# Bias rows of the first message layer, the GRU gates and the two relational layers moved into one resident float32r tensor of rounded and residual parts, with setup scratch placed in x1

A Trainium2 kernel in raw Bass, reviewed for correctness before it was run.

## The reference

~~~python
import numpy as np
import jax
import jax.numpy as jnp
def _softmax(x, axis=-1):
    return jax.nn.softmax(x, axis=axis)
def _gelu(x):
    return jax.nn.gelu(x, approximate=True)
def _silu(x):
    return jax.nn.silu(x)
def _sigmoid(x):
    return jax.nn.sigmoid(x)
def _layernorm(x, axis=-1, eps=1e-05):
    m = jnp.mean(x, axis=axis, keepdims=True)
    v = jnp.var(x, axis=axis, keepdims=True)
    return (x - m) / jnp.sqrt(v + eps)
def _scatter_add(tgt, idx, src, axis=0):
    return tgt.at[idx].add(src)
def _segment_sum(src, seg, n):
    return jax.ops.segment_sum(src, seg, n)
kernel_name = 'mk_gnn_resnorm_d2_gnn_r16_7bb477'
def setup_inputs(seed: int=0):
    np.random.seed(seed)
    _w = jnp.asarray
    def _rec_inputs():
        import jax
        import jax.numpy as jnp
        _gk = jax.random.key(seed)
        x = -8.776e-05 + 1 * jax.random.normal(jax.random.fold_in(_gk, 1), (625, 512), jnp.float32)
        src = jax.random.randint(jax.random.fold_in(_gk, 2), (10000,), 0, 625, jnp.int32)
        dst = jax.random.randint(jax.random.fold_in(_gk, 3), (10000,), 0, 625, jnp.int32)
        _o = jnp.argsort(dst, stable=True)
        src = src[_o]
        dst = dst[_o]
        edge_attr_128 = 0.000283511 + 1.00007 * jax.random.normal(jax.random.fold_in(_gk, 11), (10000, 128), jnp.float32)
        edge_type_2 = jax.random.randint(jax.random.fold_in(_gk, 13), (10000,), 0, 2, jnp.int32)
        return (x, src, dst, edge_attr_128, edge_type_2)
    x, src, dst, edge_attr_128, edge_type_2 = _rec_inputs()
    def _L0_gnn_setup():
        import jax, jax.numpy as jnp
        import numpy as np
        N, E = (625, 9375)
        HD, ED = (512, 128)
        BN_EPS = 1e-05
        key = jax.random.key(seed)
        ks = jax.random.split(key, 16)
        s = 0.02
        return {'h': jax.random.normal(ks[0], (N, HD), jnp.float32), 'edge_index': jax.random.randint(ks[1], (2, E), 0, N, jnp.int32), 'edge_attr': jax.random.normal(ks[2], (E, ED), jnp.float32), 'W1': jax.random.normal(ks[3], (HD, HD + ED), jnp.float32) * s, 'b1': jnp.zeros((HD,), jnp.float32), 'W2': jax.random.normal(ks[4], (HD, HD), jnp.float32) * s, 'b2': jnp.zeros((HD,), jnp.float32), 'W_ih': jax.random.normal(ks[5], (3 * HD, HD), jnp.float32) * s, 'W_hh': jax.random.normal(ks[6], (3 * HD, HD), jnp.float32) * s, 'b_ih': jnp.zeros((3 * HD,), jnp.float32), 'b_hh': jnp.zeros((3 * HD,), jnp.float32), 'gamma': jnp.ones((HD,), jnp.float32), 'beta': jnp.zeros((HD,), jnp.float32), 'run_mean': jnp.zeros((HD,), jnp.float32), 'run_var': jnp.ones((HD,), jnp.float32)}
    _L0_gnn_all = _L0_gnn_setup()
    _L0_gnn_in = {k: v for k, v in _L0_gnn_all.items() if k in ('W1', 'b1', 'W2', 'b2', 'W_ih', 'W_hh', 'b_ih', 'b_hh', 'gamma', 'beta', 'run_mean', 'run_var')}
    del _L0_gnn_all
    def _L1_gnn_setup():
        import jax, jax.numpy as jnp
        import numpy as np
        NUM_RELATIONS = 2
        NUM_BASES = 30
        HIDDEN = 512
        N_NODES = 625
        N_EDGES = 10000
        def rgcn_gate_layer(x, row, col, edge_type, basis, att, gate_w, root, bias):
            H = x.shape[1]
            w = jnp.einsum('rb,bio->rio', att, basis)
            x_j = x[col]
            msgs = []
            for r in range(NUM_RELATIONS):
                gate = jax.nn.sigmoid(x_j @ gate_w[r, :, 0])
                msgs.append(gate[:, None] * x_j @ w[r])
            msg = jnp.where((edge_type == 0)[:, None], msgs[0], msgs[1])
            agg = jax.ops.segment_sum(msg, row, num_segments=x.shape[0])
            return agg + x @ root + bias
        key = jax.random.key(seed)
        ks = jax.random.split(key, 16)
        H, R, B = (HIDDEN, NUM_RELATIONS, NUM_BASES)
        bound = 1.0 / np.sqrt(B * H)
        u = lambda k, shape: jax.random.uniform(k, shape, jnp.float32, -bound, bound)
        inp = {'x': jax.random.normal(ks[0], (N_NODES, H), jnp.float32), 'edge_index': jax.random.randint(ks[1], (2, N_EDGES), 0, N_NODES, jnp.int32), 'edge_type': jax.random.randint(ks[2], (N_EDGES,), 0, R, jnp.int32), 'basis1': u(ks[3], (B, H, H)), 'att1': u(ks[4], (R, B)), 'gate_w1': u(ks[5], (R, H, 1)), 'root1': u(ks[6], (H, H)), 'bias1': u(ks[7], (H,)), 'basis2': u(ks[8], (B, H, H)), 'att2': u(ks[9], (R, B)), 'gate_w2': u(ks[10], (R, H, 1)), 'root2': u(ks[11], (H, H)), 'bias2': u(ks[12], (H,))}
        return inp
    _L1_gnn_all = _L1_gnn_setup()
    _L1_gnn_in = {k: v for k, v in _L1_gnn_all.items() if k in ('basis1', 'att1', 'gate_w1', 'root1', 'bias1', 'basis2', 'att2', 'gate_w2', 'root2', 'bias2')}
    del _L1_gnn_all
    return {'x': x, 'src': src, 'dst': dst, 'edge_attr_128': edge_attr_128, 'edge_type_2': edge_type_2, 'L0_gnn_W1': _L0_gnn_in['W1'], 'L0_gnn_b1': _L0_gnn_in['b1'], 'L0_gnn_W2': _L0_gnn_in['W2'], 'L0_gnn_b2': _L0_gnn_in['b2'], 'L0_gnn_W_ih': _L0_gnn_in['W_ih'], 'L0_gnn_W_hh': _L0_gnn_in['W_hh'], 'L0_gnn_b_ih': _L0_gnn_in['b_ih'], 'L0_gnn_b_hh': _L0_gnn_in['b_hh'], 'L0_gnn_gamma': _L0_gnn_in['gamma'], 'L0_gnn_beta': _L0_gnn_in['beta'], 'L0_gnn_run_mean': _L0_gnn_in['run_mean'], 'L0_gnn_run_var': _L0_gnn_in['run_var'], 'L1_gnn_basis1': _L1_gnn_in['basis1'], 'L1_gnn_att1': _L1_gnn_in['att1'], 'L1_gnn_gate_w1': _L1_gnn_in['gate_w1'], 'L1_gnn_root1': _L1_gnn_in['root1'], 'L1_gnn_bias1': _L1_gnn_in['bias1'], 'L1_gnn_basis2': _L1_gnn_in['basis2'], 'L1_gnn_att2': _L1_gnn_in['att2'], 'L1_gnn_gate_w2': _L1_gnn_in['gate_w2'], 'L1_gnn_root2': _L1_gnn_in['root2'], 'L1_gnn_bias2': _L1_gnn_in['bias2']}
def reference(x, src, dst, edge_attr_128, edge_type_2, L0_gnn_W1, L0_gnn_b1, L0_gnn_W2, L0_gnn_b2, L0_gnn_W_ih, L0_gnn_W_hh, L0_gnn_b_ih, L0_gnn_b_hh, L0_gnn_gamma, L0_gnn_beta, L0_gnn_run_mean, L0_gnn_run_var, L1_gnn_basis1, L1_gnn_att1, L1_gnn_gate_w1, L1_gnn_root1, L1_gnn_bias1, L1_gnn_basis2, L1_gnn_att2, L1_gnn_gate_w2, L1_gnn_root2, L1_gnn_bias2):
    import jax
    import jax.numpy as jnp
    def _L0_gnn_ref(h, edge_index, edge_attr, W1, b1, W2, b2, W_ih, W_hh, b_ih, b_hh, gamma, beta, run_mean, run_var):
        import jax, jax.numpy as jnp
        import numpy as np
        N, E = (625, 9375)
        HD, ED = (512, 128)
        BN_EPS = 1e-05
        src, dst = (edge_index[0], edge_index[1])
        m_in = jnp.concatenate([h[src], edge_attr], axis=1)
        m = jax.nn.relu(m_in @ W1.T + b1) @ W2.T + b2
        agg = jax.ops.segment_sum(m, dst, num_segments=h.shape[0])
        gi = agg @ W_ih.T + b_ih
        gh = h @ W_hh.T + b_hh
        i_r, i_z, i_n = jnp.split(gi, 3, axis=1)
        h_r, h_z, h_n = jnp.split(gh, 3, axis=1)
        r = jax.nn.sigmoid(i_r + h_r)
        z = jax.nn.sigmoid(i_z + h_z)
        n = jnp.tanh(i_n + r * h_n)
        h_new = (1.0 - z) * n + z * h
        bn = gamma * (h_new - run_mean) * jax.lax.rsqrt(run_var + BN_EPS) + beta
        return h + bn
    def _L1_gnn_ref(x, edge_index, edge_type, basis1, att1, gate_w1, root1, bias1, basis2, att2, gate_w2, root2, bias2):
        import jax, jax.numpy as jnp
        import numpy as np
        NUM_RELATIONS = 2
        NUM_BASES = 30
        HIDDEN = 512
        N_NODES = 625
        N_EDGES = 10000
        def rgcn_gate_layer(x, row, col, edge_type, basis, att, gate_w, root, bias):
            H = x.shape[1]
            w = jnp.einsum('rb,bio->rio', att, basis)
            x_j = x[col]
            msgs = []
            for r in range(NUM_RELATIONS):
                gate = jax.nn.sigmoid(x_j @ gate_w[r, :, 0])
                msgs.append(gate[:, None] * x_j @ w[r])
            msg = jnp.where((edge_type == 0)[:, None], msgs[0], msgs[1])
            agg = jax.ops.segment_sum(msg, row, num_segments=x.shape[0])
            return agg + x @ root + bias
        row, col = (edge_index[0], edge_index[1])
        h = jax.nn.relu(rgcn_gate_layer(x, row, col, edge_type, basis1, att1, gate_w1, root1, bias1))
        out = rgcn_gate_layer(h, row, col, edge_type, basis2, att2, gate_w2, root2, bias2)
        return out
    edge_index = jnp.stack([src, dst])
    x = _layernorm(x + _L0_gnn_ref(x, edge_index, edge_attr_128, L0_gnn_W1, L0_gnn_b1, L0_gnn_W2, L0_gnn_b2, L0_gnn_W_ih, L0_gnn_W_hh, L0_gnn_b_ih, L0_gnn_b_hh, L0_gnn_gamma, L0_gnn_beta, L0_gnn_run_mean, L0_gnn_run_var), axis=-1)
    x = _layernorm(x + _L1_gnn_ref(x, edge_index, edge_type_2, L1_gnn_basis1, L1_gnn_att1, L1_gnn_gate_w1, L1_gnn_root1, L1_gnn_bias1, L1_gnn_basis2, L1_gnn_att2, L1_gnn_gate_w2, L1_gnn_root2, L1_gnn_bias2), axis=-1)
    return x
_drawn_inputs = setup_inputs
def setup_inputs(seed=0):
    import zlib
    import numpy as np
    out = dict(_drawn_inputs(seed))
    spreads = {'L0_gnn_b1': (0.0, 0.1),
     'L0_gnn_b2': (0.0, 0.1),
     'L0_gnn_b_ih': (0.0, 0.436),
     'L0_gnn_b_hh': (0.0, 0.635),
     'L0_gnn_gamma': (1.0, 0.2),
     'L0_gnn_beta': (0.0, 0.1),
     'L0_gnn_run_mean': (0.0, 0.1),
     'L0_gnn_run_var': (1.0, 0.6)}
    factors = {'L1_gnn_basis1': 8.0,
     'L1_gnn_att1': 8.0,
     'L1_gnn_gate_w1': 8.0,
     'L1_gnn_root1': 8.0,
     'L1_gnn_bias1': 8.0,
     'L1_gnn_basis2': 8.0,
     'L1_gnn_att2': 8.0,
     'L1_gnn_gate_w2': 8.0,
     'L1_gnn_root2': 7.264,
     'L1_gnn_bias2': 8.0}
    for name, (base, spread) in spreads.items():
        noise = np.random.default_rng([zlib.crc32(name.encode()), seed]).standard_normal(out[name].shape)
        drawn = base * np.exp(spread * noise) if base else spread * noise
        out[name] = jnp.asarray(drawn.astype(out[name].dtype))
    for name, factor in factors.items():
        out[name] = (out[name] * factor).astype(out[name].dtype)
    return out
~~~

## The kernel before

This version passed the check below.

Parts that the change does not touch are left out, as marked.

~~~python
from contextlib import ExitStack
import numpy as np
import concourse.bass as bass
from concourse import mybir
from concourse.alu_op_type import AluOpType as ALU
ACT = mybir.ActivationFunctionType
AX = mybir.AxisListType
F32 = mybir.dt.float32
F32R = mybir.dt.float32r
F16 = mybir.dt.float16
BF16 = mybir.dt.bfloat16
I32 = mybir.dt.int32
P = 128
N = 625
NT = 5
NP = NT * P
E = 10000
ET = 80
H = 512
KT = H // P
ED = 128
BASES = 30
REL = 2
UNIT = 4
UNITS = ET // UNIT
TURN = 4
TURNS = UNITS // TURN
EA_BANKS = (5, 7, 6, 6)
QTR = 4
BK = BASES * QTR
CONSTS = 8
WT = H // (QTR * 16)
HALF = NP // 2
RN = REL * NP
EXACT = 4096
GPACK = 32
PACK = 8
BN_EPS = 1e-5
LN_EPS = 1e-5
SLOTS = 2
def plan_jobs():
    jobs = [(("RT", n), "AV"[n % 2]) for n in range(NT)]
    jobs += [(("cnt", 0), "V"), (("cnt", 1), "V")]
    jobs += [(("agg", o, h), "AV"[h]) for o in range(KT) for h in range(2)]
    composed = [(("w", layer, tile), "A") for layer in range(2) for tile in range(WT)]
    jobs.insert(NT + 2, composed.pop(0))
    def source(layer, n):
# ... lines 48 to 81 left out
def gnn_kernel(nc, t):
    jobs = Jobs()
    ctx = ExitStack()
    with ctx:
        def sb(name, shape, dt=F32):
            return ctx.enter_context(nc.sbuf_tensor(name, shape, dt))
        def sem(name):
            return ctx.enter_context(nc.semaphore(name))
        x_sb = sb("x_sb", [P, NT, H])
        xT = sb("xT", [P, KT, NP])
        x1 = sb("x1", [P, NT, H])
        with nc.sbuf_tensor("CT", [P, NT, RN], F32) as CT:
            pass
        CT_r = sb("CT_r", [P, NT, RN], F32R)
        basis = sb("basis", [BK, SLOTS, QTR, 2, H])
        R = sb("R", [P, NT * H])
        RT = sb("RT", [P, KT, NP])
        W2T = sb("W2T", [P, KT, H])
        bn = sb("bn", [P, 2, H])
        ev = sb("ev", [P, 2, H])
        with nc.sbuf_tensor("X", [P, 14 * 1024], F32) as X:
            pass
        with (nc.sbuf_tensor("x_kept", [P, 4608], F32),
              nc.sbuf_tensor("rhi", [P, 2, UNIT, H], F32R) as rhi,
              nc.sbuf_tensor("rlo", [P, 2, UNIT, H], F32R) as rlo,
              nc.sbuf_tensor("oh", [P, 2, UNIT, P], F32R) as oh):
# ... lines 108 to 113 left out
        bn_rows = w_0[:, 0]
        work = X[:, 12032:14032]
        iota = sb("iota", [P, RN], F16)
        ident = sb("ident", [P, P])
        esrc = sb("esrc", [P, ET], I32)
        edst = sb("edst", [P, ET], I32)
        etyp = sb("etyp", [P, ET], I32)
        dstf = sb("dstf", [P, ET])
        keyf = sb("keyf", [P, ET])
        srcf = sb("srcf", [P, ET])
        drow = sb("drow", [ET, P], I32)
        span = sb("span", [ET, 2])
        tab = work[0:1, 0:3 * NT * ET].rearrange("p (q j t) -> p q j t", q=3, j=NT)
        has = work[0:1, 1200:1600].rearrange("p (j t) -> p j t", j=NT)
        has2 = work[0:1, 1600:2000].rearrange("p (j t) -> p j t", j=NT)
        sprow = sb("sprow", [1, 2, ET])
        uspan = sb("uspan", [1, 3, UNITS])
        winf = sb("winf", [1, UNITS + 1])
        winp = sb("winp", [1, 3, UNITS])
        wins = sb("wins", [1, UNITS], I32)
        gspf = sb("gspf", [1, 4, NT])
        flagf = sb("flagf", [1, 1])
        flag = sb("flag", [1, 1], I32)
        gspan = sb("gspan", [1, 3, NT], I32)
        rows = ev[0:1].rearrange("p s n -> p (s n)")
        gbias = W2T[0:2].rearrange("p k n -> p (k n)")[:, 0:3 * H]
        rbias = bn[0:1]
        ones = sb("ones", [2, P])
        pick = sb("pick", [2, P])
        zer = RT[:, 0, 0:H // 2].bitcast(BF16)
        cnt = sb("cnt", [P, NT])
        cntrow = iota[0:1, :].bitcast(F32)
        maskc = sb("maskc", [BK, QTR])
        att = sb("att", [BK, 2, REL])
        sel = sb("sel", [BK, 2, 4, 32])
        gw = sb("gw", [P, 2, KT, REL])
        gate = sb("gate", [P, 2, 2 * NT])
        stat = sb("stat", [P, 2, 6])
# ... lines 152 to 154 left out
        ps = ctx.enter_context(nc.psum_tensor("ps", [P, 8, 512], F32))
        flat = ps[:].rearrange("p b n -> p (b n)")
        eaT = X[:, 0:1024].rearrange("p (s n) -> p s n", s=2)
        gat = X[:, 1024:3072].rearrange("p (s n) -> p s n", s=UNIT)
        pre = x1[:, 0:UNIT]
        W1bT = X[:, 4096:4608]
        W1aT = X[:, 4608:6656].rearrange("p (k n) -> p k n", k=KT)
        u_sb = X[:, 6656:9216].rearrange("p (k n) -> p k n", k=NT)
        ohs = X[:, 9216:11776].bitcast(BF16).rearrange("p (s n) -> p s n", s=UNIT)
        ohd = X[:, 11776:12032].bitcast(BF16).rearrange("p (s n) -> p s n", s=UNIT)
        drowf = X[0:ET, 14032:14160]
        WihT = X[:, 0:6144].rearrange("p (k n) -> p k n", k=KT)
        WhhT = X[:, 6144:12288].rearrange("p (k n) -> p k n", k=KT)
# ... lines 168 to 170 left out
        h1 = x_sb
        root = [xT[:, :, 0:H], W2T[:, :, :]]
        idx_in = sem("idx_in")
        span_in = sem("span_in")
        const_in = sem("const_in")
        w1a_in = sem("w1a_in")
        xt_in = [sem(f"xt_in{n}") for n in range(NT)]
        x_in = sem("x_in")
        w1b_in = sem("w1b_in")
        rows_in = sem("rows_in")
        w2_in = sem("w2_in")
        gbias_in = sem("gbias_in")
        rbias_in = sem("rbias_in")
        gru_in = sem("gru_in")
        ea_in = [sem(f"ea_in{i}") for i in range(2)]
        gat_in = [sem(f"gat_in{i}") for i in range(4)]
        basis_in = [sem(f"basis_in{i}") for i in range(SLOTS)]
        root_in = [sem("root_in0"), sem("root_in1")]
        w_in = [sem("w_in0"), sem("w_in1")]
        w_out = [sem("w_out0"), sem("w_out1")]
        u_out = sem("u_out")
        y_out = sem("y_out")
# ... lines 193 to 221 left out
        sd_ready = sem("sd_ready")
        x1_ready = sem("x1_ready")
        cnt_ready = sem("cnt_ready")
        m_hi_ready = sem("m_hi_ready")
# ... lines 226 to 228 left out
        def drained_by(eng, name):
            e, n = jobs.drains[name]
            eng.wait_ge(drained[e], n)
        def full(eng, name):
            eng.wait_ge(bank_full, jobs.at[name] + 1)
        def windows(eng, tile):
            v = eng.value_load(wins[0:1, bass.ds(tile, 1)], min_val=0, max_val=PACK * PACK * (NT + 1) * UNITS)
            first = (v % PACK).with_bounds(min_val=0, max_val=NT - 1)
            end = (v // PACK % PACK).with_bounds(min_val=1, max_val=NT)
# ... lines 238 to 241 left out
            end = (v // GPACK % GPACK).with_bounds(min_val=1, max_val=UNITS)
            return [first, end, v // (GPACK * GPACK)]
        block = ctx.enter_context(nc.Block())
        @block.sync
        def _(sp):
            for a, b in ((drow[:], t["dstrow"]), (tab, t["tab"]), (ident[:], t["ident"])):
                sp.dma_start(a, b).then_inc(span_in, 16)
            for a, b in ((esrc, t["src"]), (edst, t["dst"]), (etyp, t["typ"]), (iota, t["iota"])):
                sp.dma_start(a[:], b).then_inc(idx_in, 16)
            sp.dma_start(rows, t["rows"]).then_inc(rows_in, 16)
            sp.dma_start(W1aT, t["W1aT"]).then_inc(w1a_in, 16)
            for n in range(NT):
                sp.dma_start(xT[:, :, n * P:(n + 1) * P], t["xT"][:, :, n * P:(n + 1) * P]
                             ).then_inc(xt_in[n], 16)
            for a, b in ((pick, t["pick"]), (maskc, t["maskc"]), (att, t["att"]), (gw, t["gw"])):
                sp.dma_start(a[:], b).then_inc(const_in, 16)
            for i, a in enumerate(t["bn"]):
                sp.dma_start(bn_rows[:, i], a.broadcast_to([P, H])).then_inc(const_in, 16)
            sp.dma_start(W1bT, t["W1bT"]).then_inc(w1b_in, 16)
            sp.dma_start(x_sb[:], t["x"]).then_inc(x_in, 16)
            sp.dma_start(W2T[:], t["W2T"]).then_inc(w2_in, 16)
            def load_basis(c):
                layer, tile, half = c // (2 * WT), c // 2 % WT, c % 2
                if c >= SLOTS:
                    old = c - SLOTS
                    if old % 2:
                        full(sp, ("w", old // (2 * WT), old // 2 % WT))
                    else:
                        sp.wait_ge(basis_used, old // 2 + 1)
                src = t["basis"][layer].rearrange(
                    "b (c w g h s) o -> (b c) w g h (s o)", c=QTR, w=WT, g=4, h=2)[:, tile, :, half]
                sp.dma_start(basis[:, c % SLOTS].rearrange("p g s o -> p g (s o)"),
                             src).then_inc(basis_in[c % SLOTS], 16)
# ... lines 275 to 288 left out
            for name, _ in jobs.list:
                if name[0] == "w":
                    _, layer, tile = name
                    for _ in range(2):
                        if nb < 2 * WT * 2:
                            load_basis(nb)
                            nb += 1
                    drained_by(sp, name)
                    sp.dma_start(t["w"][layer][tile], ev[:, tile % 2]).then_inc(w_out[tile % 2], 16)
                    if tile == WT - 1:
                        for s in range(2):
                            sp.wait_ge(w_out[s], 16 * (layer + 1) * WT // 2)
                        if layer == 1:
                            sp.wait_ge(x1_ready, NT)
                        for r in range(REL):
                            for k in range(KT):
                                src = t["w"][layer].rearrange(
                                    "w (g r c s) o -> r c (w g) s o", g=4, r=REL, c=QTR)[r, k]
                                sp.dma_start(w_sb[layer][:, r, k], src).then_inc(w_in[layer], 16)
                if name == ("agg", KT - 1, 1):
                    full(sp, name)
                    sp.dma_start(gbias, t["gbias"]).then_inc(gbias_in, 16)
                if name == ("in", NT - 1):
                    full(sp, name)
                    sp.dma_start(root[0], t["root"][0]).then_inc(root_in[0], 16)
                    sp.dma_start(root[1], t["root"][1]).then_inc(root_in[1], 16)
                    sp.wait_ge(x1_ready, NT)
                    sp.dma_start(rbias, t["rbias"]).then_inc(rbias_in, 16)
            for n in range(NT):
                sp.wait_ge(out_ready, n + 1)
                sp.dma_start(t["out"][n * P:(n + 1) * P, :], h1[:, n]).then_inc(y_out, 16)
            sp.wait_ge(y_out, 16 * NT)
            sp.wait_ge(u_out, 16 * NT)
        @block.gpsimd
        def _(pool):
            pool.wait_ge(idx_in, 64)
            pool.wait_ge(u_out, 16 * NT)
            for e in range(ET):
                pool.wait_ge(pre_ready, e + 1)
                nc.gpsimd.indirect_dma_start(
                    gat[:, e % 4], None, t["u"][:, :],
                    bass.IndirectOffsetOnAxis(ap=esrc[:, e:e + 1], axis=0)).then_inc(gat_in[e % 4], 16)
        @block.scalar
        def _(act):
# ... lines 333 to 343 left out
            act.wait_ge(var_ready, 1)
            nc.scalar.activation(bn[:, 0], bn[:, 1], ACT.Sqrt).then_inc(std_ready, 1)
            with act.Fori(0, UNITS // 2) as it:
                for h in range(2):
# ... lines 348 to 355 left out
            for name, e in jobs.list:
# ... lines 357 to 361 left out
                if e == "A":
# ... lines 363 to 383 left out
                    ins.then_inc(drained["A"], 1)
                if name == ("agg", KT - 1, 1):
                    act.wait_ge(flag_ready, 1)
                    many = act.value_load(flag[0:1, 0:1], min_val=0, max_val=1)
# ... lines 388 to 392 left out
                if kind == "M":
                    _, layer, m, r = name
                    full(act, name)
                    drained_by(act, ("gate", layer, m))
                    if layer == 0:
                        full(act, ("in", NT - 1))
                    else:
                        full(act, ("out", 0, NT - 1))
                    nc.scalar.activation(Mhi[:, m, r], bank, ACT.Copy,
                                         scale=gate[:, layer, 2 * m + r:2 * m + r + 1]).then_inc(m_hi_ready, 1)
                if kind == "in":
# ... lines 404 to 406 left out
                    nc.scalar.activation(sd[:, 0, 0:1], mv[:, 0, 1:2], ACT.Sqrt,
                                         bias=epst[:, 0:1]).then_inc(sd_ready, 1)
                if kind == "out" and name[1] == 1:
                    act.wait_ge(x1_sum, NT + name[2] + 1)
                    nc.scalar.activation(sd[:, 0, 0:1], mv[:, 0, 1:2], ACT.Sqrt,
                                         bias=epst[:, 0:1]).then_inc(sd_ready, 1)
        @block.vector
        def _(dve):
            steps = [0]
            def step(ins):
                steps[0] += 1
                ins.then_inc(dve_step, 1)
                dve.wait_ge(dve_step, steps[0])
            dve.nop().then_inc(hot_ready, UNITS * UNIT)
            dve.nop().then_inc(oh_ready, NT * UNIT)
            dve.memset(ones[:], 1.0)
            dve.memset(epst[:], LN_EPS)
            dve.memset(sel[:], 0.0)
            step(dve.memset(winf[:, 0:1], 0.0))
            dve.memset(zer, 0.0).then_inc(setup_ready, 1)
            dve.wait_ge(span_in, 48)
            step(dve.tensor_scalar(drow[:], drow[:], P.bit_length() - 1, None, ALU.arith_shift_right))
            step(dve.tensor_copy(drowf, drow[:]))
            dve.tensor_reduce(span[:, 0:1], drowf, AX.X, ALU.min)
            dve.tensor_reduce(span[:, 1:2], drowf, AX.X, ALU.max).then_inc(span_ready, 1)
            dve.wait_ge(idx_in, 64)
            dve.tensor_copy(srcf[:], esrc[:])
            dve.tensor_copy(dstf[:], edst[:])
            step(dve.tensor_copy(keyf[:], etyp[:]))
            step(dve.tensor_scalar(keyf[:], keyf[:], 0.0, float(NP), ALU.not_equal, ALU.mult))
            step(dve.tensor_tensor(keyf[:], keyf[:], srcf[:], ALU.add))
            dve.wait_ge(span_row, 1)
            step(dve.tensor_copy(sprow[:, 0:2], ps[0:1, 4, 0:2 * ET].rearrange("p (q t) -> p q t", q=2)))
            by_unit = sprow[:, 0:2].rearrange("p q (u s) -> p q u s", s=UNIT)
            dve.tensor_reduce(uspan[:, 0], by_unit[:, 0], AX.X, ALU.min)
            step(dve.tensor_reduce(uspan[:, 1], by_unit[:, 1], AX.X, ALU.max))
            step(nc.vector.scalar_tensor_tensor(out=uspan[:, 2], in0=uspan[:, 1], scalar=1.0,
                                                in1=uspan[:, 0], op0=ALU.add, op1=ALU.subtract))
            step(dve.tensor_tensor_scan(winf[:, 1:UNITS + 1], uspan[:, 2], uspan[:, 2], 0.0, ALU.add, ALU.bypass))
            dve.tensor_scalar(winp[:, 1], uspan[:, 1], 1.0, None, ALU.add)
            step(dve.tensor_tensor(winp[:, 2], winf[:, 0:UNITS], uspan[:, 0], ALU.subtract))
            step(dve.tensor_scalar(winp[:, 2], winp[:, 2], float(NT), float(PACK), ALU.add, ALU.mult))
            step(dve.tensor_tensor(winp[:, 2], winp[:, 2], winp[:, 1], ALU.add))
            step(dve.tensor_scalar(winp[:, 2], winp[:, 2], float(PACK), None, ALU.mult))
            dve.tensor_tensor(wins[:], winp[:, 2], uspan[:, 0], ALU.add)
            rows_of = [sprow[:, q:q + 1, :].broadcast_to([1, NT, ET]) for q in range(2)]
            dve.tensor_tensor(has, rows_of[0], tab[:, 0], ALU.is_le)
            step(dve.tensor_tensor(has2, rows_of[1], tab[:, 0], ALU.is_ge))
            step(dve.tensor_tensor(has, has, has2, ALU.mult))
            step(dve.tensor_tensor(has2, has, tab[:, 2], ALU.mult))
            dve.tensor_reduce(gspf[:, 0], has2, AX.X, ALU.max)
            step(dve.tensor_tensor(has, has, tab[:, 1], ALU.mult))
            step(dve.tensor_reduce(gspf[:, 1], has, AX.X, ALU.max))
            step(dve.tensor_scalar(gspf[:, 0], gspf[:, 0], -1.0, float(ET), ALU.mult, ALU.add))
            step(dve.tensor_scalar(gspf[:, 0], gspf[:, 0], float(ET - 1), None, ALU.min))
            step(nc.vector.scalar_tensor_tensor(out=gspf[:, 1], in0=gspf[:, 0], scalar=1.0,
                                                in1=gspf[:, 1], op0=ALU.add, op1=ALU.max))
            step(dve.tensor_scalar(gspf[:, 1], gspf[:, 1], float(UNIT - 1), None, ALU.add))
            step(dve.tensor_copy(gspan[:, 0:2], gspf[:, 0:2]))
            step(dve.tensor_scalar(gspan[:, 0:2], gspan[:, 0:2], UNIT.bit_length() - 1, None, ALU.arith_shift_right))
            step(dve.tensor_copy(gspf[:, 0:2], gspan[:, 0:2]))
            step(dve.tensor_tensor(gspf[:, 2], gspf[:, 1], gspf[:, 0], ALU.subtract))
# ... lines 469 to 472 left out
            step(dve.tensor_scalar(gspf[:, 3], gspf[:, 3], float(GPACK), None, ALU.mult))
            dve.tensor_tensor(gspan[:, 2], gspf[:, 3], gspf[:, 0], ALU.add).then_inc(spans_in_sbuf, 1)
            dve.wait_ge(spans_in_sbuf, 1)
            ahead = unit_span(dve, 0)
# ... lines 477 to 487 left out
            dve.nop().then_inc(lo_ready, UNIT)
            dve.wait_ge(const_in, 16 * CONSTS)
            step(dve.tensor_scalar(bn[:, 1], bn_rows[:, 3], BN_EPS, None, ALU.add))
            dve.nop().then_inc(var_ready, 1)
# ... lines 492 to 516 left out
            def one_hots(it, h, j, before):
                if before is None:
                    dve.wait_ge(sums_done, it * TURN + h + 1)
                for s in range(UNIT):
                    if before is not None:
                        dve.wait_ge(oh_free, (j + before) * UNIT + s + 1)
                    dve.tensor_scalar(oh[:, h % 2, s], iota[:, bass.ds(j * P, P)],
                                      dstf[:, bass.ds(it * (TURN * UNIT) + h * UNIT + s, 1)], None,
                                      ALU.is_equal).then_inc(oh_ready, 1)
            def unit(it, h, bounds, last=False):
                first, end, before = bounds
                one_hots(it, h, first, None)
# ... lines 529 to 538 left out
                return ahead
            def turn(it, last=False):
                bounds = windows(dve, it * TURN)
                for h in range(TURN):
# ... lines 543 to 550 left out
            last.then_inc(cnt_ready, 1)
            def layer_norm(rows_in, rows_out, turn, done):
                dve_bn = dve.bn_stats(stat[:, 0], rows_in)
                step(dve_bn)
# ... lines 555 to 557 left out
                dve.tensor_scalar(rows_out, rows_in, mv[:, 0, 0:1], sd[:, 0, 1:2], ALU.subtract,
                                  ALU.mult).then_inc(done, 1)
            for name, e in jobs.list:
                kind = name[0]
                bank = ps[:, jobs.bank(name)]
                if e == "V":
# ... lines 564 to 570 left out
                    elif kind == "agg":
                        ins = dve.tensor_copy(aggT[:, name[1], HALF:NP], bank[:, 0:HALF])
                    elif kind == "hn":
                        drained_by(dve, ("r", name[1]))
                        ins = dve.tensor_tensor(gru[:, 2], bank, gru[:, 0], ALU.mult)
                    elif kind == "in":
                        drained_by(dve, ("hn", name[1]))
                        ins = dve.tensor_tensor(gru[:, 2], bank, gru[:, 2], ALU.add)
                    elif kind == "M":
                        _, layer, m, r = name
                        dve.wait_ge(m_hi_ready, layer * NT * REL + m * REL + r + 1)
                        ins = nc.vector.scalar_tensor_tensor(
                            out=Mlo[:, m, r], in0=bank, scalar=gate[:, layer, 2 * m + r:2 * m + r + 1],
                            in1=Mhi[:, m, r].bitcast(F32), op0=ALU.mult, op1=ALU.subtract)
                    elif kind == "out":
                        ins = dve.tensor_tensor(h1[:, name[2]], bank, x1[:, name[2]], ALU.add)
                    ins.then_inc(drained["V"], 1)
                if kind == "in":
# ... lines 589 to 593 left out
                    step(dve.tensor_tensor(gru[:, 2], x_sb[:, n], gru[:, 3], ALU.subtract))
                    step(dve.tensor_tensor(gru[:, 2], gru[:, 1], gru[:, 2], ALU.mult))
                    step(dve.tensor_tensor(gru[:, 3], gru[:, 2], gru[:, 3], ALU.add))
                    step(dve.tensor_tensor(gru[:, 2], gru[:, 3], bn[:, 0], ALU.mult))
                    step(dve.tensor_tensor(gru[:, 2], gru[:, 2], bn[:, 1], ALU.add))
                    step(nc.vector.scalar_tensor_tensor(out=gru[:, 3], in0=x_sb[:, n], scalar=2.0,
                                                        in1=gru[:, 2], op0=ALU.mult, op1=ALU.add))
                    layer_norm(gru[:, 3], x1[:, n], n, x1_ready)
                if name == ("cnt", 1):
                    drained_by(dve, name)
                    step(dve.tensor_reduce(flagf[:], cntrow[0:1, 0:NP], AX.X, ALU.max))
                    dve.tensor_scalar(flag[:], flagf[:], float(EXACT), None, ALU.is_gt).then_inc(flag_ready, 1)
                if kind == "out" and name[1] == 1:
                    drained_by(dve, name)
                    layer_norm(h1[:, name[2]], h1[:, name[2]], NT + name[2], out_ready)
        @block.tensor
        def _(pe):
            pe.nop().then_inc(hot_free, UNIT + UNITS * UNIT)
            pe.nop().then_inc(oh_free, UNIT + NT * UNIT)
            pe.wait_ge(rows_in, 16)
            pe.wait_ge(setup_ready, 1)
            pe.wait_ge(span_ready, 1)
            for q in range(2):
                mm = pe.matmul(ps[0:1, 4, q * ET:(q + 1) * ET], span[:, q:q + 1], ident[0:ET, 0:ET],
                               start=True, stop=True)
            mm.then_inc(span_row, 1)
            def source_rows(n):
                pe.wait_ge(w1a_in, 16)
                pe.wait_ge(xt_in[n], 16)
                if n >= 2:
                    pe.wait_ge(u_drained, n - 1)
                bank = ps[:, 6 + n % 2]
                pe.matmul(bank, ones[0:1, :], rows[0:1, 0:H], start=True, stop=False)
                for k in range(KT):
                    mm = pe.matmul(bank, xT[:, k, n * P:(n + 1) * P], W1aT[:, k], start=False,
                                   stop=(k == KT - 1))
                mm.then_inc(u_acc, 1)
            source_rows(0)
            source_rows(1)
            pe.wait_ge(spans_in_sbuf, 1)
            ahead = unit_span(pe, 0)
            for j in range(NT):
# ... lines 636 to 638 left out
                for bank in banks:
                    pe.matmul(bank, zer[:, 0:P], zer[:, 0:bank.shape[1]], start=True, stop=True)
                (first, end, before), ahead = ahead, unit_span(pe, (j + 1) % NT)
                with pe.Fori(first, end) as g:
                    for s in range(UNIT):
                        pe.wait_ge(hot_ready, (g + before) * UNIT + s + 1)
                        for c, bank in enumerate(banks):
                            mm = pe.matmul(bank, ohd[:, s], ohs[:, s, 512 * c:512 * c + bank.shape[1]],
                                           start=False, stop=True, skip_group_check=True)
                        mm.then_inc(hot_free, 1)
                pe.matmul(banks[2], zer[:, 0:P], zer[:, 0:banks[2].shape[1]], start=False, stop=True,
                          skip_group_check=True).then_inc(ct_acc, 1)
                if j + 2 < NT:
                    source_rows(j + 2)
# ... lines 653 to 655 left out
            for n in range(NT):
                pe.matmul(ps[:, n], zer[:, 0:P], zer, start=True, stop=True)
            pe.nop().then_inc(ea_done, 2 * UNIT)
            pe.nop().then_inc(sums_done, 2)
            def attributes(it, h, s):
# ... lines 661 to 663 left out
                pe.matmul(ps[:, EA_BANKS[s]], eaT[:, h % 2, s * P:(s + 1) * P], W1bT,
                          start=True, stop=True).then_inc(ea_done, 1)
            def sums(it, h, span):
                first, end, before = span
# ... lines 668 to 675 left out
                pe.matmul(ps[:, 0, 0:64], zer[:, 0:P], zer[:, 0:64], start=False, stop=True,
                          skip_group_check=True).then_inc(sums_done, 1)
            def unit(it, h):
                attributes(it, h + 1, 0)
# ... lines 680 to 691 left out
            sums(TURNS - 1, TURN - 1, windows(pe, UNITS - 1))
            pe.matmul(ps[:, 7, 0:64], zer[:, 0:P], zer[:, 0:64], start=True, stop=True).then_inc(r_acc, 1)
            nb = 0
            for n, (name, _) in enumerate(jobs.list):
# ... lines 696 to 707 left out
                elif kind == "cnt":
                    pe.wait_ge(cnt_ready, 1)
                    a, b = ((0, 3), (3, NT))[name[1]]
                    for m in range(a, b):
                        mm = pe.matmul(bank[0:1, (m - a) * P:(m - a + 1) * P], cnt[:, m:m + 1], ident[:],
                                       start=True, stop=True)
                elif kind == "agg":
                    _, o, h = name
                    if (o, h) == (0, 0):
                        for q in range(NT):
                            drained_by(pe, ("RT", q))
                        drained_by(pe, ("cnt", 1))
                        pe.wait_ge(w2_in, 16)
                    cols = slice(h * HALF, (h + 1) * HALF)
                    pe.matmul(bank[:, 0:HALF], rows[0:1, H + o * P:H + (o + 1) * P], cntrow[0:1, cols],
                              start=True, stop=False)
                    for k in range(KT):
                        mm = pe.matmul(bank[:, 0:HALF], W2T[:, k, o * P:(o + 1) * P], RT[:, k, cols],
                                       start=False, stop=(k == KT - 1))
                elif kind in ("r", "z", "hn", "in"):
                    m = name[1]
                    if kind == "r" and m == 0:
                        pe.wait_ge(gru_in, 32)
                        pe.wait_ge(gbias_in, 16)
                        drained_by(pe, ("agg", KT - 1, 0))
                        drained_by(pe, ("agg", KT - 1, 1))
                    q = {"r": 0, "z": 1, "hn": 2, "in": 2}[kind]
                    cols = slice(q * H, (q + 1) * H)
                    K = 2 if kind in "rz" else 1
                    if kind == "hn":
                        pe.matmul(bank, pick[:], gbias[:, cols], start=True, stop=False)
                    else:
                        pe.matmul(bank, ones[0:K, :], gbias[0:K, cols], start=True, stop=False)
                    parts = [(aggT, WihT)] * (kind != "hn") + [(xT, WhhT)] * (kind != "in")
                    for i, (a, w) in enumerate(parts):
                        for k in range(KT):
                            mm = pe.matmul(bank, a[:, k, m * P:(m + 1) * P], w[:, k, cols], start=False,
                                           stop=(i == len(parts) - 1 and k == KT - 1))
                elif kind == "w":
                    _, layer, tile = name
                    pe.wait_ge(sel_ready, 1)
                    for half in range(2):
# ... lines 750 to 759 left out
                elif kind == "xT":
                    _, layer, m = name
                    if layer == 0:
                        pe.wait_ge(x1_ready, m + 1)
                        src = x1
                    else:
                        drained_by(pe, ("out", 0, m))
                        src = h1
                    for k in range(KT):
                        mm = pe.transpose(bank[:, k * P:(k + 1) * P], src[:, m, k * P:(k + 1) * P], ident[:])
                elif kind == "gate":
                    _, layer, m = name
                    drained_by(pe, ("xT", layer, m))
                    pe.wait_ge(const_in, 16 * CONSTS)
                    for k in range(KT):
                        mm = pe.matmul(bank[:, 0:REL], RT[:, k, m * P:(m + 1) * P], gw[:, layer, k],
                                       start=(k == 0), stop=(k == KT - 1))
                elif kind == "M":
# ... lines 778 to 780 left out
                        pe.wait_ge(w_in[layer], 16 * REL * KT)
                    for k in range(KT):
                        mm = pe.matmul(bank, RT[:, k, m * P:(m + 1) * P], w_sb[layer][:, r, k],
                                       start=(k == 0), stop=(k == KT - 1))
                elif kind == "out":
                    _, layer, m = name
                    if m == 0:
                        pe.wait_ge(ct_rounded, NT)
                        pe.wait_ge(root_in[layer], 16)
                        pe.wait_ge(rbias_in, 16)
                    pe.matmul(bank, ones[0:1, :], rbias[0:1, layer], start=True, stop=False)
                    for k in range(KT):
                        pe.matmul(bank, RT[:, k, m * P:(m + 1) * P], root[layer][:, k], start=False, stop=False)
                    def sources(counts, dt):
                        for q in range(NT * REL):
                            n, r = q // REL, q % REL
                            if m == 0:
                                drained_by(pe, ("M", layer, n, r))
                            for half in (Mhi, Mlo):
                                last = q == NT * REL - 1 and half is Mlo
                                mm = pe.matmul(bank, counts[:, n, r * NP + m * P:r * NP + (m + 1) * P],
                                               half[:, n, r].bitcast(dt), start=False, stop=last)
                        mm.then_inc(bank_full, 1)
                    with pe.If(many < 1):
# ... lines 805 to 809 left out
def kernel(**inputs):
    import concourse.bacc as bacc
    from concourse.bass_utils import run_bass_kernel_spmd
    a = {k: np.asarray(v) for k, v in inputs.items()}
    f32 = np.float32
    def edge_columns(v, fill):
        return np.ascontiguousarray(np.concatenate([v, np.full(ET * P - E, fill, v.dtype)]).reshape(ET, P).T)
    def k_tiles(m):
        return np.ascontiguousarray(m.reshape(-1, P, m.shape[1]).transpose(1, 0, 2))
    x = np.concatenate([a["x"], np.zeros((NP - N, H), f32)])
    ea = np.concatenate([a["edge_attr_128"], np.zeros((ET * P - E, ED), f32)])
    W1 = a["L0_gnn_W1"]
    arrays = {
        "src": edge_columns(a["src"], NP - 1),
        "dst": edge_columns(a["dst"], NP - 1),
        "dstrow": np.ascontiguousarray(edge_columns(a["dst"], NP - 1).T),
        "tab": np.stack(np.broadcast_arrays(np.arange(NT, dtype=f32)[:, None], np.arange(1, ET + 1, dtype=f32),
                                            np.arange(ET, 0, -1, dtype=f32)))[None],
        "typ": edge_columns(a["edge_type_2"], 0),
        "x": k_tiles(x),
        "xT": k_tiles(x.T),
        "eaT": np.ascontiguousarray(ea.T),
        "W1aT": k_tiles(W1[:, :H].T),
        "W1bT": np.ascontiguousarray(W1[:, H:].T),
        "W2T": k_tiles(a["L0_gnn_W2"].T),
        "WihT": k_tiles(a["L0_gnn_W_ih"].T),
        "WhhT": k_tiles(a["L0_gnn_W_hh"].T),
        "rows": np.concatenate([a["L0_gnn_b1"], a["L0_gnn_b2"]])[None],
        "gbias": np.stack([a["L0_gnn_b_ih"], a["L0_gnn_b_hh"]]),
        "rbias": np.stack([a["L1_gnn_bias1"], a["L1_gnn_bias2"]])[None],
        "gamma": a["L0_gnn_gamma"][None],
        "beta": a["L0_gnn_beta"][None],
        "mean": a["L0_gnn_run_mean"][None],
        "var": a["L0_gnn_run_var"][None],
        "basis1": a["L1_gnn_basis1"],
        "basis2": a["L1_gnn_basis2"],
        "root1": k_tiles(a["L1_gnn_root1"]),
        "root2": k_tiles(a["L1_gnn_root2"]),
        "att": np.ascontiguousarray(np.repeat(np.stack([a["L1_gnn_att1"], a["L1_gnn_att2"]]).transpose(2, 0, 1),
                                              QTR, axis=0)),
        "gw": np.ascontiguousarray(np.stack([a["L1_gnn_gate_w1"], a["L1_gnn_gate_w2"]])[..., 0]
                                   .reshape(2, REL, KT, P).transpose(3, 0, 2, 1)),
        "iota": np.tile(np.arange(RN, dtype=np.float16), (P, 1)),
        "ident": np.eye(P, dtype=f32),
        "pick": np.stack([np.zeros(P, f32), np.ones(P, f32)]),
        "maskc": np.tile(np.eye(QTR, dtype=f32), (BASES, 1)),
    }
    nc = bacc.Bacc("TRN2", target_bir_lowering=False, num_devices=1)
    ins = {f"in_{k}": np.ascontiguousarray(v) for k, v in arrays.items()}
    t = {k[3:]: nc.dram_tensor(k, v.shape, mybir.dt.from_np(v.dtype), kind="ExternalInput").ap()
         for k, v in ins.items()}
    t["basis"] = [t["basis1"], t["basis2"]]
    t["root"] = [t["root1"], t["root2"]]
    t["bn"] = [t["gamma"], t["beta"], t["mean"], t["var"]]
    t["u"] = nc.dram_tensor("u_rows", (NP, H), F32, kind="Internal").ap()
    w = [nc.dram_tensor(f"w_layer{i}", (WT, P, H), F32, kind="Internal").ap() for i in range(2)]
    t["w"] = w
    t["out"] = nc.dram_tensor("out_rows", (NP, H), F32, kind="ExternalOutput").ap()
# ... lines 868 to 871 left out
~~~

## The change

The bias terms of the first message layer, the GRU gates and the two relational layers used to be single fp32 rows, some of them loaded late into borrowed buffers. They now live in one tensor loaded at the start, which the Vector engine splits into a float32r rounded row and a float32r remainder row. One short float32r matmul of two or four rows against a selector then opens each of their accumulation groups. The late loads and their waits go away, and two setup tensors and the raw bias move into `x1`, which is idle at that time, so that the new tensors fit.

~~~diff
--- before.py
+++ after.py
@@ -27,9 +27,9 @@
 TURNS = UNITS // TURN
 EA_BANKS = (5, 7, 6, 6)
 QTR = 4
 BK = BASES * QTR
-CONSTS = 8
+CONSTS = 7
 WT = H // (QTR * 16)
 HALF = NP // 2
 RN = REL * NP
 EXACT = 4096
@@ -119,10 +119,10 @@
         edst = sb("edst", [P, ET], I32)
         etyp = sb("etyp", [P, ET], I32)
         dstf = sb("dstf", [P, ET])
         keyf = sb("keyf", [P, ET])
-        srcf = sb("srcf", [P, ET])
-        drow = sb("drow", [ET, P], I32)
+        srcf = x1[:, 3, P:P + ET]
+        drow = x1[0:ET, 3, 0:P].bitcast(I32)
         span = sb("span", [ET, 2])
         tab = work[0:1, 0:3 * NT * ET].rearrange("p (q j t) -> p q j t", q=3, j=NT)
         has = work[0:1, 1200:1600].rearrange("p (j t) -> p j t", j=NT)
         has2 = work[0:1, 1600:2000].rearrange("p (j t) -> p j t", j=NT)
@@ -134,13 +134,14 @@
         gspf = sb("gspf", [1, 4, NT])
         flagf = sb("flagf", [1, 1])
         flag = sb("flag", [1, 1], I32)
         gspan = sb("gspan", [1, 3, NT], I32)
-        rows = ev[0:1].rearrange("p s n -> p (s n)")
-        gbias = W2T[0:2].rearrange("p k n -> p (k n)")[:, 0:3 * H]
-        rbias = bn[0:1]
-        ones = sb("ones", [2, P])
-        pick = sb("pick", [2, P])
+        rows = ev[0:1, 1]
+        bias = sb("bias", [P, 2, H], F32R)
+        bias_raw = x1[:, 0:2]
+        picks = sb("picks", [P, 2, P], F32R)
+        picks_raw = x1[:, 2, 0:2 * P].rearrange("p (q n) -> p q n", q=2)
+        halves = sb("halves", [P, 2])
         zer = RT[:, 0, 0:H // 2].bitcast(BF16)
         cnt = sb("cnt", [P, NT])
         cntrow = iota[0:1, :].bitcast(F32)
         maskc = sb("maskc", [BK, QTR])
@@ -178,10 +179,10 @@
         x_in = sem("x_in")
         w1b_in = sem("w1b_in")
         rows_in = sem("rows_in")
         w2_in = sem("w2_in")
-        gbias_in = sem("gbias_in")
-        rbias_in = sem("rbias_in")
+        bias_in = sem("bias_in")
+        bias_ready = sem("bias_ready")
         gru_in = sem("gru_in")
         ea_in = [sem(f"ea_in{i}") for i in range(2)]
         gat_in = [sem(f"gat_in{i}") for i in range(4)]
         basis_in = [sem(f"basis_in{i}") for i in range(SLOTS)]
@@ -247,14 +248,16 @@
             for a, b in ((drow[:], t["dstrow"]), (tab, t["tab"]), (ident[:], t["ident"])):
                 sp.dma_start(a, b).then_inc(span_in, 16)
             for a, b in ((esrc, t["src"]), (edst, t["dst"]), (etyp, t["typ"]), (iota, t["iota"])):
                 sp.dma_start(a[:], b).then_inc(idx_in, 16)
+            for a, b in ((bias_raw, t["bias"]), (picks_raw, t["picks"]), (halves[:], t["halves"])):
+                sp.dma_start(a, b).then_inc(bias_in, 16)
             sp.dma_start(rows, t["rows"]).then_inc(rows_in, 16)
             sp.dma_start(W1aT, t["W1aT"]).then_inc(w1a_in, 16)
             for n in range(NT):
                 sp.dma_start(xT[:, :, n * P:(n + 1) * P], t["xT"][:, :, n * P:(n + 1) * P]
                              ).then_inc(xt_in[n], 16)
-            for a, b in ((pick, t["pick"]), (maskc, t["maskc"]), (att, t["att"]), (gw, t["gw"])):
+            for a, b in ((maskc, t["maskc"]), (att, t["att"]), (gw, t["gw"])):
                 sp.dma_start(a[:], b).then_inc(const_in, 16)
             for i, a in enumerate(t["bn"]):
                 sp.dma_start(bn_rows[:, i], a.broadcast_to([P, H])).then_inc(const_in, 16)
             sp.dma_start(W1bT, t["W1bT"]).then_inc(w1b_in, 16)
@@ -304,17 +307,12 @@
                             for k in range(KT):
                                 src = t["w"][layer].rearrange(
                                     "w (g r c s) o -> r c (w g) s o", g=4, r=REL, c=QTR)[r, k]
                                 sp.dma_start(w_sb[layer][:, r, k], src).then_inc(w_in[layer], 16)
-                if name == ("agg", KT - 1, 1):
-                    full(sp, name)
-                    sp.dma_start(gbias, t["gbias"]).then_inc(gbias_in, 16)
                 if name == ("in", NT - 1):
                     full(sp, name)
                     sp.dma_start(root[0], t["root"][0]).then_inc(root_in[0], 16)
                     sp.dma_start(root[1], t["root"][1]).then_inc(root_in[1], 16)
-                    sp.wait_ge(x1_ready, NT)
-                    sp.dma_start(rbias, t["rbias"]).then_inc(rbias_in, 16)
             for n in range(NT):
                 sp.wait_ge(out_ready, n + 1)
                 sp.dma_start(t["out"][n * P:(n + 1) * P, :], h1[:, n]).then_inc(y_out, 16)
             sp.wait_ge(y_out, 16 * NT)
@@ -418,13 +416,18 @@
                 ins.then_inc(dve_step, 1)
                 dve.wait_ge(dve_step, steps[0])
             dve.nop().then_inc(hot_ready, UNITS * UNIT)
             dve.nop().then_inc(oh_ready, NT * UNIT)
-            dve.memset(ones[:], 1.0)
             dve.memset(epst[:], LN_EPS)
             dve.memset(sel[:], 0.0)
             step(dve.memset(winf[:, 0:1], 0.0))
             dve.memset(zer, 0.0).then_inc(setup_ready, 1)
+            dve.wait_ge(bias_in, 48)
+            dve.tensor_copy(picks[:], picks_raw)
+            step(dve.tensor_copy(bias[:], bias_raw))
+            step(dve.tensor_scalar(bias_raw, bias_raw, halves[:, 0:1], None, ALU.mult))
+            nc.vector.scalar_tensor_tensor(out=bias[:], in0=bias[:].bitcast(F32), scalar=halves[:, 1:2],
+                                           in1=bias_raw, op0=ALU.mult, op1=ALU.add).then_inc(bias_ready, 1)
             dve.wait_ge(span_in, 48)
             step(dve.tensor_scalar(drow[:], drow[:], P.bit_length() - 1, None, ALU.arith_shift_right))
             step(dve.tensor_copy(drowf, drow[:]))
             dve.tensor_reduce(span[:, 0:1], drowf, AX.X, ALU.min)
@@ -609,22 +612,25 @@
         @block.tensor
         def _(pe):
             pe.nop().then_inc(hot_free, UNIT + UNITS * UNIT)
             pe.nop().then_inc(oh_free, UNIT + NT * UNIT)
-            pe.wait_ge(rows_in, 16)
+            pe.wait_ge(bias_ready, 1)
             pe.wait_ge(setup_ready, 1)
             pe.wait_ge(span_ready, 1)
             for q in range(2):
                 mm = pe.matmul(ps[0:1, 4, q * ET:(q + 1) * ET], span[:, q:q + 1], ident[0:ET, 0:ET],
                                start=True, stop=True)
             mm.then_inc(span_row, 1)
+            def add_bias(bank, which, part, terms=4, pick=0):
+                at = slice(32 * part, 32 * part + terms)
+                pe.matmul(bank, picks[at, pick], bias[at, which], start=True, stop=False)
             def source_rows(n):
                 pe.wait_ge(w1a_in, 16)
                 pe.wait_ge(xt_in[n], 16)
                 if n >= 2:
                     pe.wait_ge(u_drained, n - 1)
                 bank = ps[:, 6 + n % 2]
-                pe.matmul(bank, ones[0:1, :], rows[0:1, 0:H], start=True, stop=False)
+                add_bias(bank, 1, 0, 2)
                 for k in range(KT):
                     mm = pe.matmul(bank, xT[:, k, n * P:(n + 1) * P], W1aT[:, k], start=False,
                                    stop=(k == KT - 1))
                 mm.then_inc(u_acc, 1)
@@ -716,29 +722,28 @@
                     if (o, h) == (0, 0):
                         for q in range(NT):
                             drained_by(pe, ("RT", q))
                         drained_by(pe, ("cnt", 1))
+                        pe.wait_ge(rows_in, 16)
                         pe.wait_ge(w2_in, 16)
                     cols = slice(h * HALF, (h + 1) * HALF)
-                    pe.matmul(bank[:, 0:HALF], rows[0:1, H + o * P:H + (o + 1) * P], cntrow[0:1, cols],
+                    pe.matmul(bank[:, 0:HALF], rows[0:1, o * P:(o + 1) * P], cntrow[0:1, cols],
                               start=True, stop=False)
                     for k in range(KT):
                         mm = pe.matmul(bank[:, 0:HALF], W2T[:, k, o * P:(o + 1) * P], RT[:, k, cols],
                                        start=False, stop=(k == KT - 1))
                 elif kind in ("r", "z", "hn", "in"):
                     m = name[1]
                     if kind == "r" and m == 0:
                         pe.wait_ge(gru_in, 32)
-                        pe.wait_ge(gbias_in, 16)
                         drained_by(pe, ("agg", KT - 1, 0))
                         drained_by(pe, ("agg", KT - 1, 1))
                     q = {"r": 0, "z": 1, "hn": 2, "in": 2}[kind]
                     cols = slice(q * H, (q + 1) * H)
-                    K = 2 if kind in "rz" else 1
                     if kind == "hn":
-                        pe.matmul(bank, pick[:], gbias[:, cols], start=True, stop=False)
+                        add_bias(bank, 0, q, pick=1)
                     else:
-                        pe.matmul(bank, ones[0:K, :], gbias[0:K, cols], start=True, stop=False)
+                        add_bias(bank, 0, q, 4 if kind in "rz" else 2)
                     parts = [(aggT, WihT)] * (kind != "hn") + [(xT, WhhT)] * (kind != "in")
                     for i, (a, w) in enumerate(parts):
                         for k in range(KT):
                             mm = pe.matmul(bank, a[:, k, m * P:(m + 1) * P], w[:, k, cols], start=False,
@@ -786,10 +791,9 @@
                     _, layer, m = name
                     if m == 0:
                         pe.wait_ge(ct_rounded, NT)
                         pe.wait_ge(root_in[layer], 16)
-                        pe.wait_ge(rbias_in, 16)
-                    pe.matmul(bank, ones[0:1, :], rbias[0:1, layer], start=True, stop=False)
+                    add_bias(bank, 1, 1 + layer, 2)
                     for k in range(KT):
                         pe.matmul(bank, RT[:, k, m * P:(m + 1) * P], root[layer][:, k], start=False, stop=False)
                     def sources(counts, dt):
                         for q in range(NT * REL):
@@ -818,9 +822,18 @@
         return np.ascontiguousarray(m.reshape(-1, P, m.shape[1]).transpose(1, 0, 2))
     x = np.concatenate([a["x"], np.zeros((NP - N, H), f32)])
     ea = np.concatenate([a["edge_attr_128"], np.zeros((ET * P - E, ED), f32)])
     W1 = a["L0_gnn_W1"]
+    bias = np.zeros((P, 2, H), f32)
+    for part in range(3):
+        bias[32 * part:32 * part + 2, 0] = a["L0_gnn_b_ih"][part * H:(part + 1) * H]
+        bias[32 * part + 2:32 * part + 4, 0] = a["L0_gnn_b_hh"][part * H:(part + 1) * H]
+        bias[32 * part:32 * part + 2, 1] = a[("L0_gnn_b1", "L1_gnn_bias1", "L1_gnn_bias2")[part]]
+    odd = np.arange(P)[:, None] % 2
     arrays = {
+        "bias": bias,
+        "halves": np.concatenate([odd, 1 - 2 * odd], axis=1).astype(f32),
+        "picks": np.stack([np.ones((P, P), f32), np.tile((np.arange(P)[:, None] % 4 > 1).astype(f32), (1, P))], axis=1),
         "src": edge_columns(a["src"], NP - 1),
         "dst": edge_columns(a["dst"], NP - 1),
         "dstrow": np.ascontiguousarray(edge_columns(a["dst"], NP - 1).T),
         "tab": np.stack(np.broadcast_arrays(np.arange(NT, dtype=f32)[:, None], np.arange(1, ET + 1, dtype=f32),
@@ -833,11 +846,9 @@
         "W1bT": np.ascontiguousarray(W1[:, H:].T),
         "W2T": k_tiles(a["L0_gnn_W2"].T),
         "WihT": k_tiles(a["L0_gnn_W_ih"].T),
         "WhhT": k_tiles(a["L0_gnn_W_hh"].T),
-        "rows": np.concatenate([a["L0_gnn_b1"], a["L0_gnn_b2"]])[None],
-        "gbias": np.stack([a["L0_gnn_b_ih"], a["L0_gnn_b_hh"]]),
-        "rbias": np.stack([a["L1_gnn_bias1"], a["L1_gnn_bias2"]])[None],
+        "rows": a["L0_gnn_b2"][None],
         "gamma": a["L0_gnn_gamma"][None],
         "beta": a["L0_gnn_beta"][None],
         "mean": a["L0_gnn_run_mean"][None],
         "var": a["L0_gnn_run_var"][None],
@@ -850,9 +861,8 @@
         "gw": np.ascontiguousarray(np.stack([a["L1_gnn_gate_w1"], a["L1_gnn_gate_w2"]])[..., 0]
                                    .reshape(2, REL, KT, P).transpose(3, 0, 2, 1)),
         "iota": np.tile(np.arange(RN, dtype=np.float16), (P, 1)),
         "ident": np.eye(P, dtype=f32),
-        "pick": np.stack([np.zeros(P, f32), np.ones(P, f32)]),
         "maskc": np.tile(np.eye(QTR, dtype=f32), (BASES, 1)),
     }
     nc = bacc.Bacc("TRN2", target_bir_lowering=False, num_devices=1)
     ins = {f"in_{k}": np.ascontiguousarray(v) for k, v in arrays.items()}
~~~

## The check

The check is the build for the chip, then a run in the instruction-level simulator with its race detector on. The run must end, and the outputs must be finite and agree with the reference within bounds. The ways it can end:

A. it passes
B. a data race: two accesses to the same memory (SBUF, PSUM or DRAM) that nothing orders, a PSUM bank conflict among them
C. a semaphore race: a wait that different increments can meet, or an increment or clear that is not ordered with a wait and can change what the wait sees
D. deadlock or hang: instructions wait on each other for ever, whether the build finds the cycle, the simulator stops, or the run times out
E. NaN or inf turns up in an output or on the way
F. wrong values: finite, but they differ from the reference by more than the check allows
G. a read of memory that was never written or still holds another tile's data, or an access out of bounds
H. the build refuses the kernel: no space, an operand or instruction that the hardware rules do not allow, or a check of the builder such as low-precision accumulation
I. the chip stops the program with an error

## The review, before the run

**Split arithmetic.** The host puts each vector in an even and an odd partition. `halves` is (0, 1) on even rows and (1, -1) on odd rows. `tensor_copy(bias[:], bias_raw)` rounds, and `bias_raw` is then multiplied by `halves[:, 0:1]`. The final op gives hi·1 + 0 on even rows and -hi + raw on odd rows. The two rows therefore sum to the bias up to the residual's own rounding. The dependent ops are wrapped in `step`, and the last increments `bias_ready`.

**Selection.**
- `r` and `z` take four rows of part 0 or 1, which is b_ih plus b_hh.
- `in` takes two rows of part 2, which is b_ih alone.
- `hn` takes four rows with `pick=1`. The mask `p % 4 > 1` is [0, 0, 1, 1] on rows 64 to 67, leaving b_hh.
- `source_rows` reads rows 0 and 1 of column block 1, which is b1.
- `out` reads rows 32 or 64 through `1 + layer`.

All shapes are [K,128] by [K,512].

**x1 as scratch.** `bias_raw` takes slots 0 and 1, `picks_raw` takes slot 2 columns 0:256, `drow` takes slot 3 columns 0:128, and `srcf` takes slot 3 columns 128:208. These are disjoint. The raw reads and in-place updates are on the Vector engine, after the `bias_in` 48 or `span_in` 48 waits. `pre = x1[:, 0:UNIT]` covers the same bytes but belongs to the edge phase. The Tensor engine reaches that phase only after `bias_ready` and `spans_in_sbuf`, and the latter follows the last visible use of `srcf`. `x1` as layer-norm output comes later still.

**Semaphore counts.** Three DMAs of 16 match `bias_in` 48. The constants are three tensors plus four `bn` rows, seven, matching `CONSTS = 7`. `rows_in` is now awaited at the first `agg`, the first reader of `rows`.

**rows in ev.** `rows = ev[0:1, 1]` holds b2 at the bytes it had before. Composed tile 0 writes `ev[:, 0]` and does not touch it. Tile 1's overwrite is ordered as in the passing version.

**Removed waits.** `sp.wait_ge(x1_ready, NT)` after `("in", NT - 1)` protected the old write into `bn`. The layer-1 weight load keeps its own `x1_ready` wait. The layer-0 load goes to `w_0`, whose early contents `bn_rows` are consumed during setup. Both root loads still follow `full(sp, name)`. Dropping `gbias` leaves `W2T` with only its original load and root[1].

**Deadlock.** The bias DMAs wait on nothing. The Vector engine reaches `bias_ready` and `span_ready` without needing the Tensor engine.

**PSUM.** The bias matmul still has `start=True` over 128 partitions and the whole bank. float32r and fp32 terms already shared one group in `out`. The partition starts are 0, 32 and 64, legal row positions in the Trainium skill's "TensorE: Matmul & The Clock Gate". A full-row matmul follows each short one, as before.

**float32r rules.** Both operands are float32r tensors written by Vector ops with that output type, as with `Mlo`.

**Space.** This deserves the least trust, together with float32r at K=2 or 4 from partitions 32 and 64, which no earlier code exercised. New tensors cost 4096 + 1024 + about 32 bytes per partition. Removed ones return 320 + 512 + 512 + 512. The net growth is about 3.3 KB.

Adding the visible allocations, and taking `w_0` as 16 KB outside the 57,344-byte `X` area, gives roughly 212,500 bytes. The Trainium skill's "SBUF — State Buffer" leaves about 208 KiB, or 212,992. That is tight but fits. Leaving `srcf` and `drow` separate would overflow, which explains their move.

**Left-out lines.** A remaining use of `ones` or `pick` would break the build. Every use that the groups need appears in the diff, so this is unlikely.

Chances: A 0.85, B 0.03, C 0.01, D 0.02, E 0.01, F 0.02, G 0.01, H 0.045, I 0.005.

Forecast: A

## The result

The version passed the check.

## An earlier try

An earlier version of this change failed with a data race:

~~~text
RaceCondition: Single-core race (core 0)
WRITE(ev) without proper synchronization with prior op READ(ev) which is PE instruction #680, but this WRITE is only synchronized with PE instructions through #674.
Prior Instruction I-3648 :  PE Matmult wait:S[dve_drained]>=1 out=[dt.float32@ps_set+512:[[4096, 128], [1, 320]]] in=[dt.float32@iota_set+320:[[640, 1], [1, 320]], dt.float32@ev_set:[[1024, 1], [1, 128]]] start_tensor_calc=True stop_tensor_calc=False tile_size=(32, 128) tile_position=(0, 0) 
Current Instruction I-661 : ACT TensorCopy wait:S[bank_full]>=8 out=[dt.float32@ev_set:[[1024, 128], [1, 512]]] in=[dt.float32@ps_set+3584:[[4096, 128], [1, 512]]]  update:S[act_drained]++1
~~~

From that version to this one:

~~~diff
--- before.py
+++ after.py
@@ -129,19 +129,19 @@
         sprow = sb("sprow", [1, 2, ET])
         uspan = sb("uspan", [1, 3, UNITS])
         winf = sb("winf", [1, UNITS + 1])
         winp = sb("winp", [1, 3, UNITS])
         wins = sb("wins", [1, UNITS], I32)
         gspf = sb("gspf", [1, 4, NT])
         flagf = sb("flagf", [1, 1])
         flag = sb("flag", [1, 1], I32)
         gspan = sb("gspan", [1, 3, NT], I32)
-        rows = ev[0:1, 0]
+        rows = ev[0:1, 1]
         bias = sb("bias", [P, 2, H], F32R)
         bias_raw = x1[:, 0:2]
         picks = sb("picks", [P, 2, P], F32R)
         picks_raw = x1[:, 2, 0:2 * P].rearrange("p (q n) -> p q n", q=2)
         halves = sb("halves", [P, 2])
         zer = RT[:, 0, 0:H // 2].bitcast(BF16)
         cnt = sb("cnt", [P, NT])
         cntrow = iota[0:1, :].bitcast(F32)
         maskc = sb("maskc", [BK, QTR])
~~~

## Why

**`rows` in `ev`.** An earlier try decides this place. The only line that differs between it and this version is `rows = ev[0:1, 0]` against `rows = ev[0:1, 1]`.

In `plan_jobs`, five `RT` jobs and two `cnt` jobs come first, so `jobs.insert(NT + 2, composed.pop(0))` makes composed tile 0 of layer 0 job 7. Its drain waits for `bank_full` at 8, the value in the race report. That covers jobs 0 to 7 and none of the `agg` matmuls behind them.

The reported read takes `ev_set` at offset 0 and `iota_set+320`, and writes `ps_set+512`. That is the bias matmul of `("agg", 0, 1)`, because `HALF` is 320. The write is the Scalar engine's copy of 512 columns into slot 0 of `ev`. Nothing ordered it after that read, so b2 could be overwritten before use.

Before the change, slot 0 held b1, whose shown reader is `source_rows`, ahead of the job loop. b2 was in slot 1, since it was read at `H + o * P`. The new line returns b2 to those bytes. The placement of tile 1, the next writer of slot 1, is left out. The passing runs before and after support its ordering.

**The split.** `step(dve.tensor_copy(bias[:], bias_raw))` completes before `bias_raw` is scaled in place, and that step completes before the last op reads both. With `halves` (0, 1) on even rows and (1, -1) on odd rows, the last op leaves the rounded value and the remainder. A missing `step` around the scaling would let the last op run against unfinished data. That is not run.

**Selectors.** `r` and `z` sum four rows, and `in` sums rows 64 and 65. `hn` uses `pick=1`, whose mask `p % 4 > 1` keeps rows 66 and 67, the rounded and remainder rows of the third part of b_hh. Using `pick=0` there would add the third part of b_ih inside the product with the reset gate and give wrong values. That is not run.

**Scratch in `x1`.** `pre = x1[:, 0:UNIT]` covers slots 0 to 3, so it overlaps all the new scratch. The Tensor engine waits on `bias_ready` at its start and on `spans_in_sbuf` before the count loop. The second comes from a Vector op placed after the last shown uses of `drow` and `srcf`. The attribute matmuls come later in the same stream. The writer of `pre` is in left-out lines, so its link to those matmuls rests on the passing run with the race detector on.

**Counts.** Three DMAs into `bias_in` give 48, the awaited value. Three constants and four `bn` rows give 7 × 16 = 112, matching `CONSTS = 7`. Keeping 8 would ask for 128 and the waits would never be met. That is not run. The first reader of `rows` now has its own `pe.wait_ge(rows_in, 16)`.

**Removed waits.** `sp.wait_ge(x1_ready, NT)` stood before the load of `rbias` into `bn`, and that load is gone. The layer 1 weight load keeps its own `x1_ready` wait, and both root loads still follow `full(sp, name)`.

**Not settled.** The build accepted the space, but the exact margin is not shown. How close the outputs came to the bounds is not shown either. No run isolates the float32r split from a single rounded row.

## On a chip

The pass does not show that a chip rounds float32r operands as the simulator does, nor that it runs these two- and four-row float32r matmuls from partitions 0, 32 and 64 with the same result. The Trainium skill's "TensorE: Matmul & The Clock Gate" gives those starts as legal row positions, but nothing shown gives float32r's precision on silicon.

## The review in hindsight

The forecast was right. The step that bore most weight was "`rows = ev[0:1, 1]` holds b2 at the bytes it had before. Composed tile 0 writes `ev[:, 0]` and does not touch it." The earlier try, with slot 0 in that line, failed on exactly that overlap.

The counts of 48 and seven, the two-row split and the `hn` mask were each worked out with numbers, and the passing run agrees with them.

Two steps were weaker than they read. The space total assumed that `w_0` lies outside `X`, a layout in left-out lines. "Leaving `srcf` and `drow` separate would overflow" rests on that estimate and was not run. The argument for `pre` followed the Tensor engine alone and did not say that the writer of `pre` is not visible.

Space, together with the short float32r matmuls, was named the least trusted place. The narrowest one shown by a run was the choice of slot in `ev`, which the review closed in one short paragraph without saying that slot 0 would race. Placing tile 0 at job 7, ahead of every `agg` job, would have shown how close that was.

## What to carry to other kernels

When a tensor that borrows part of a shared buffer shrinks, check which bytes the remaining data takes and which writer comes next there. A region that was safe for data already consumed can be a race for data read later. Place the writer in job order and compare the semaphore value it waits for with the position of the last reader. When loads are added to or taken from a semaphore, recount its total against every wait.
